# A change to a kernel

A Trainium2 kernel in Tile for eight cores. Each change is traced through the code before it is run; then its result is given, and at the end why.

## The inputs

From the reference program:

~~~python
kernel_name = 'mk_adj_preln_d2_adj_r2_c30c23'
~~~

The reference program's inputs, by name, type and shape, before any split over the cores:

~~~text
x: bfloat16 [8, 1024, 128]
adj: bfloat16 [1024, 1024]
L0_gnn_W: bfloat16 [128, 128]
L0_gnn_b_lin: bfloat16 [128]
L0_gnn_b: bfloat16 [128]
L1_gnn_Wc: bfloat16 [128, 128]
L1_gnn_bc: bfloat16 [128]
L1_gnn_g1: bfloat16 [128]
L1_gnn_be1: bfloat16 [128]
L1_gnn_Wq: bfloat16 [128, 128]
L1_gnn_Wk: bfloat16 [128, 128]
L1_gnn_Wv: bfloat16 [128, 128]
L1_gnn_Wo: bfloat16 [128, 128]
L1_gnn_bo: bfloat16 [128]
L1_gnn_g2: bfloat16 [128]
L1_gnn_be2: bfloat16 [128]
L1_gnn_W1: bfloat16 [128, 256]
L1_gnn_b1: bfloat16 [256]
L1_gnn_W2: bfloat16 [256, 128]
L1_gnn_b2: bfloat16 [128]
L1_gnn_g3: bfloat16 [128]
L1_gnn_be3: bfloat16 [128]
~~~

## The kernel

This version passes the check below. Lines that stand in the diff are not repeated here, as marked.

~~~python
# ... lines 1 to 6 stand in the diff
ALU = mybir.AluOpType
P = 128
# ... lines 9 to 18 stand in the diff
    nc = tc.nc
    out = outs[0]
# ... lines 21 to 139 stand in the diff
        nc.scalar.activation(out=V0[:, :, 0:128], in_=ps[:].rearrange("p (t d) -> p t d", t=NT), func=AF.Copy)
        xb = const("xb", [P, NT, D], F32)
        bb = const("bb", [P, D], F32)
# ... lines 143 to 224 stand in the diff
                nc.tensor.matmul(ps[:, hf * 512 : hf * 512 + 512], lhsT=hT[:, m * P : (m + 1) * P],
# ... lines 226 to 365 stand in the diff
~~~

## The check

Each version is built for the chip and then run in the instruction-level simulator with its race detector on. The run must end, and the outputs must be finite and agree with the reference within bounds. A version can fail by a data race, a semaphore race, a deadlock, NaN or inf, wrong values, a read of memory that it has not written, or a refusal by the build. The simulator fills memory that was never written with NaN and refuses most reads of bytes that still belong to an earlier tile. Tile gives a tile its slot at its first write; tiles of one tag take their slots in the order in which the code first writes them, while other ready work may be reordered; a deadlock over slots is found when the kernel is built. The race detector takes semaphore waits and drains, with what follows from them, as order. Queue order serves between TensorE's matmuls and transposes, except in the row-tile case below; on another engine it does not order a compute instruction's write after an earlier compute instruction's read, whatever the distance. It also counts as data races, when nothing orders them, two engines on one PSUM bank and 32-partition quadrant, reads included; two matmuls from different row tiles of one tiling mode into one bank and quadrant; and two Pool instructions in which different Q7 cores both read or both write the same 16 partitions, the cores being counted from each operand's start partition. A wait on an engine's compute instruction covers its earlier compute instructions. Most reads of SBUF or PSUM bytes last written under another tensor's name are refused, padding included.

## Change 1, to the kernel above

~~~diff
--- before.py
+++ after.py
@@ -1,6 +1,7 @@
 from concourse import bass, mybir
 from concourse.masks import make_identity
-from concourse.kernels.custom_comms.mesh import tile_mesh_allgather_device
+from concourse.libnrt import ArmIdentity
+from concourse.replica_groups import get_dma_mask_from_physical
 BF = mybir.dt.bfloat16
 F32 = mybir.dt.float32
 AF = mybir.ActivationFunctionType
@@ -9,10 +10,12 @@
 NT = 8
 N = 1024
 D = 128
+H = 4
 EPS = 1e-5
 L0_SHIFT = 50.0
-CHEB_STEPS = 6
-RHO = 0.65
+CHEB_STEPS = 4
+RHO = 0.6
+CHUNKS = ((0, 4), (4, 2), (6, 2))
 def input_shard_spec():
     return {"x": (("core_a", "core_b", "hbm"), None, None)}
 def kernel(tc, ins, outs):
@@ -21,119 +24,121 @@
     with (
         tc.tile_pool(name="const", bufs=1) as cp,
         tc.tile_pool(name="work", bufs=2) as wp,
-        tc.tile_pool(name="prob", bufs=3) as pp,
+        tc.tile_pool(name="prob", bufs=8) as pp,
         tc.tile_pool(name="small", bufs=4) as sp,
         tc.tile_pool(name="psS", bufs=2, space=bass.MemoryType.PSUM) as psS,
         tc.tile_pool(name="psB", bufs=4, space=bass.MemoryType.PSUM) as psB,
     ):
-        def S_ps():
-            return psS.tile([P, 1024], F32, name="ps_s", tag="s")
+        def S_ps(dt=F32):
+            return psS.tile([P, 1024], dt, name="ps_s", tag="s")
         def B_ps(shape=(P, 512), dt=F32):
             return psB.tile(list(shape), dt, name="ps_b", tag="b")
         def const(name, shape, dt=BF):
             return cp.tile(list(shape), dt, name=name)
+        x_sb = const("x_sb", [P, NT, D])
+        for c, (t0, nb) in enumerate(CHUNKS):
+            eng = nc.scalar if c == 0 else nc.sync
+            eng.dma_start(out=x_sb[:, t0 : t0 + nb], in_=ins["x"][0, t0 * P : (t0 + nb) * P].rearrange("(p t) d -> p t d", t=nb))
         nc.scalar.preload_act_table_set("natural_log_exp_and_others")
-        x_sb = const("x_sb", [P, NT, D])
-        xv = ins["x"][0].rearrange("(t p) d -> p t d", p=P)
-        nc.sync.dma_start(out=x_sb[:, 0:4], in_=xv[:, 0:4])
-        nc.scalar.dma_start(out=x_sb[:, 4:8], in_=xv[:, 4:8])
+        ident = const("ident", [P, P])
+        make_identity(nc, ident[:])
+        ones = const("ones", [P, P])
+        nc.vector.memset(ones[:], 1.0)
         W0 = const("W0", [P, D])
         nc.sync.dma_start(out=W0[:], in_=ins["L0_gnn_W"][:, :])
-        def col(name, key, dt=F32, eng=nc.gpsimd):
+        def col(name, key):
             n = ins[key].shape[0] // P
             raw = const(name + "_raw", [P, n])
-            eng.dma_start(out=raw[:], in_=ins[key][:].rearrange("(t p) -> p t", p=P))
-            t = const(name, [P, n], dt)
+            nc.sync.dma_start(out=raw[:], in_=ins[key][:].rearrange("(t p) -> p t", p=P))
+            t = const(name, [P, n], F32)
             nc.gpsimd.tensor_copy(out=t[:], in_=raw[:])
             return t
-        def row(name, key, eng=nc.gpsimd):
+        def row(name, key):
             t = const(name, [P, D])
-            eng.dma_start(out=t[:], in_=ins[key][:].partition_broadcast(P))
+            nc.sync.dma_start(out=t[:], in_=ins[key][:].partition_broadcast(P))
             return t
-        blin_c = col("blin_c", "L0_gnn_b_lin")
         A = const("A", [P, NT, N])
         for t in range(NT):
-            eng = (nc.sync, nc.scalar)[t % 2]
-            eng.dma_start(out=A[:, t], in_=ins["adj"][t * P : (t + 1) * P, :])
+            nc.sync.dma_start(out=A[:, t], in_=ins["adj"][t * P : (t + 1) * P, :])
+            if t == 0:
+                blin_c = col("blin_c", "L0_gnn_b_lin")
         blin_r = row("blin_r", "L0_gnn_b_lin")
         b_r = row("b_r", "L0_gnn_b")
         wts = {}
         for k in ("Wc", "Wq", "Wk", "Wv", "Wo"):
             wts[k] = const(k, [P, D])
             nc.sync.dma_start(out=wts[k][:], in_=ins["L1_gnn_" + k][:, :])
+        bc_r = row("bc_r", "L1_gnn_bc")
+        g1c = col("g1c", "L1_gnn_g1")
+        be1c = col("be1c", "L1_gnn_be1")
+        bo_r = row("bo_r", "L1_gnn_bo")
+        g2c = col("g2c", "L1_gnn_g2")
+        be2c = col("be2c", "L1_gnn_be2")
         W1 = const("W1", [P, 256])
         nc.sync.dma_start(out=W1[:], in_=ins["L1_gnn_W1"][:, :])
         W2 = const("W2", [P, 2, D])
         nc.sync.dma_start(out=W2[:], in_=ins["L1_gnn_W2"][:, :].rearrange("(t p) d -> p t d", p=P))
-        g1c = col("g1c", "L1_gnn_g1")
-        be1c = col("be1c", "L1_gnn_be1")
-        g2c = col("g2c", "L1_gnn_g2")
-        be2c = col("be2c", "L1_gnn_be2")
         b1c = col("b1c", "L1_gnn_b1")
-        bc_r = row("bc_r", "L1_gnn_bc")
-        bo_r = row("bo_r", "L1_gnn_bo")
         b2_r = row("b2_r", "L1_gnn_b2")
         g3_r = row("g3_r", "L1_gnn_g3")
         be3_r = row("be3_r", "L1_gnn_be3")
-        ident = const("ident", [P, P])
-        make_identity(nc, ident[:])
-        ones = const("ones", [P, P])
-        nc.vector.memset(ones[:], 1.0)
-        k1024 = const("k1024", [P, P])
-        nc.vector.memset(k1024[:], 1024.0)
         onesf = const("onesf", [P, P], F32)
         nc.vector.memset(onesf[:], 1.0)
+        mhalf = const("mhalf", [P, NT], F32)
+        nc.vector.memset(mhalf[:], -0.5)
+        sh_t = const("sh_t", [P, 1], F32)
+        nc.vector.memset(sh_t[:], -L0_SHIFT)
         eps_t = const("eps_t", [P, 1], F32)
         nc.vector.memset(eps_t[:], EPS)
-        sh_t = const("sh_t", [P, 1], F32)
-        nc.vector.memset(sh_t[:], -L0_SHIFT)
-        def ln_stats(src, nt):
+        def ln(dst, src, nt, rstd="act", sides=None):
             st = sp.tile([P, nt, 6], F32, name="st", tag=f"st{nt}")
+            mv = sp.tile([P, nt, 2], F32, name="mv", tag=f"mv{nt}")
             for t in range(nt):
-                nc.vector.bn_stats(out=st[:, t], in_=src[:, t])
-            d = sp.tile([P, nt], F32, name="d", tag=f"d{nt}")
-            nc.vector.tensor_tensor(out=d[:], in0=st[:, :, 1], in1=st[:, :, 4], op=ALU.subtract)
-            vs = sp.tile([P, nt], F32, name="vs", tag=f"vs{nt}")
-            nc.vector.tensor_tensor(out=vs[:], in0=st[:, :, 2], in1=st[:, :, 5], op=ALU.add)
-            q = sp.tile([P, nt], F32, name="q", tag=f"q{nt}")
-            nc.vector.scalar_tensor_tensor(out=q[:], in0=d[:], scalar=32.0, in1=d[:], op0=ALU.mult, op1=ALU.mult)
-            v = sp.tile([P, nt], F32, name="v", tag=f"v{nt}")
-            nc.vector.tensor_tensor(out=v[:], in0=vs[:], in1=q[:], op=ALU.add)
-            sm = sp.tile([P, nt], F32, name="sm", tag=f"sm{nt}")
-            nc.vector.tensor_tensor(out=sm[:], in0=st[:, :, 1], in1=st[:, :, 4], op=ALU.add)
-            lv = sp.tile([P, nt], F32, name="lv", tag=f"lv{nt}")
-            nc.scalar.activation(out=lv[:], in_=v[:], func=AF.Ln, bias=eps_t[:], scale=1.0 / D)
+                nc.vector.bn_stats(out=st[:, t], in_=src(t))
+            for t in range(nt):
+                nc.vector.bn_aggr(out=mv[:, t], in_=st[:, t])
             r = sp.tile([P, nt], F32, name="r", tag=f"r{nt}")
-            nc.scalar.activation(out=r[:], in_=lv[:], func=AF.Exp, scale=-0.5)
-            nmr = sp.tile([P, nt], F32, name="nmr", tag=f"nmr{nt}")
-            nc.vector.scalar_tensor_tensor(out=nmr[:], in0=sm[:], scalar=-0.5, in1=r[:], op0=ALU.mult, op1=ALU.mult)
-            return r, nmr
-        def ln_apply(dst, src, nt, r, nmr, func=AF.Identity, dve=()):
+            if rstd == "act":
+                lv = sp.tile([P, nt], F32, name="lv", tag=f"lv{nt}")
+                nc.scalar.activation(out=lv[:], in_=mv[:, :, 1], func=AF.Ln, bias=eps_t[:])
+                nc.scalar.activation(out=r[:], in_=lv[:], func=AF.Exp, scale=-0.5)
+            else:
+                ve = sp.tile([P, nt], F32, name="ve", tag=f"ve{nt}")
+                nc.vector.tensor_scalar(out=ve[:], in0=mv[:, :, 1], scalar1=EPS, scalar2=None, op0=ALU.add)
+                nc.gpsimd.tensor_tensor(out=r[:], in0=ve[:], in1=mhalf[:, 0:nt], op=ALU.pow)
             for t in range(nt):
-                if t in dve:
-                    nc.vector.tensor_scalar(out=dst[:, t], in0=src[:, t], scalar1=r[:, t : t + 1],
-                                            scalar2=nmr[:, t : t + 1], op0=ALU.mult, op1=ALU.add)
-                else:
-                    nc.scalar.activation(out=dst[:, t], in_=src[:, t], func=func,
-                                         scale=r[:, t : t + 1], bias=nmr[:, t : t + 1])
-        def transpose8(src, nt=8):
+                eng = nc.vector if sides is None else sides[t]
+                eng.tensor_scalar(out=dst(t), in0=src(t), scalar1=mv[:, t, 0:1], scalar2=r[:, t : t + 1],
+                                  op0=ALU.subtract, op1=ALU.mult)
+        def transposes(src, nt):
             ps = B_ps((P, nt * P), BF)
             for t in range(nt):
-                nc.tensor.transpose(ps[:, t * P : (t + 1) * P], src[:, t], ident[:])
+                nc.tensor.transpose(ps[:, t * P : (t + 1) * P], src(t), ident[:])
             return ps
-        xr = const("xr", [P, NT, D])
-        r0, nmr0 = ln_stats(x_sb, NT)
-        ln_apply(xr, x_sb, NT, r0, nmr0, AF.Relu)
+        def relu_to_cols(dst, ps, t0, nb, eng):
+            o = dst[:, t0 * P : (t0 + nb) * P].rearrange("d (p t) -> d t p", t=nb)
+            i = ps[:].rearrange("d (t p) -> d t p", t=nb)
+            if eng is nc.scalar:
+                nc.scalar.activation(out=o, in_=i, func=AF.Relu)
+            else:
+                nc.vector.tensor_scalar(out=o, in0=i, scalar1=0.0, scalar2=None, op0=ALU.max)
+        xz = const("xz", [P, NT, D])
         xrT = const("xrT", [P, N])
-        ps = transpose8(xr)
-        nc.vector.tensor_copy(out=xrT[:], in_=ps[:])
+        for t0, nb in ((0, 4), (4, 4)):
+            ln(lambda t: xz[:, t0 + t], lambda t: x_sb[:, t0 + t], 4)
+        for k, (t0, nb) in enumerate(CHUNKS):
+            relu_to_cols(xrT, transposes(lambda t: xz[:, t0 + t], nb), t0, nb, nc.scalar if k == 1 else nc.vector)
         hT = const("hT", [P, N])
         ps = S_ps()
         for hf in range(2):
-            nc.tensor.matmul(ps[:, hf * 512 : hf * 512 + 512], lhsT=W0[:], rhs=xrT[:, hf * 512 : hf * 512 + 512], start=True, stop=True)
-        nc.vector.tensor_scalar(out=hT[:], in0=ps[:], scalar1=blin_c[:, 0:1], scalar2=None, op0=ALU.add)
+            sl = slice(hf * 512, hf * 512 + 512)
+            nc.tensor.matmul(ps[:, sl], lhsT=W0[:], rhs=xrT[:, sl], start=True, stop=True)
+            if hf == 0:
+                nc.scalar.activation(out=hT[:, sl], in_=ps[:, sl], func=AF.Identity, bias=blin_c[:])
+            else:
+                nc.vector.tensor_scalar(out=hT[:, sl], in0=ps[:, sl], scalar1=blin_c[:], scalar2=None, op0=ALU.add)
         V0 = const("V0", [P, NT, 129])
-        nc.vector.memset(V0[:, :, 128:129], 1.0)
+        nc.gpsimd.memset(V0[:, :, 128:129], 1.0)
         ps = S_ps()
         for t in range(NT):
             nc.tensor.matmul(ps[:, t * P : (t + 1) * P], lhsT=xrT[:, t * P : (t + 1) * P], rhs=W0[:], start=True, stop=True)
@@ -143,82 +148,95 @@
         nc.gpsimd.tensor_tensor(out=bb[:], in0=blin_r[:], in1=b_r[:], op=ALU.add)
         nc.gpsimd.tensor_tensor(out=xb[:], in0=x_sb[:], in1=bb[:].unsqueeze(1).broadcast_to([P, NT, D]), op=ALU.add)
         AT = const("AT", [P, NT, N])
+        dps = B_ps((P, 2 * NT))
         for t in range(NT):
             ps = B_ps((P, N), BF)
             for j in range(NT):
                 nc.tensor.transpose(ps[:, j * P : (j + 1) * P], A[:, t, j * P : (j + 1) * P], ident[:])
             src = ps[:].rearrange("p (j i) -> p j i", j=NT)
             dst = AT[:, :, t * P : (t + 1) * P]
-            if t % 2:
+            if t % 3 == 2:
+                nc.scalar.activation(out=dst, in_=src, func=AF.Copy)
+            else:
                 nc.vector.tensor_copy(out=dst, in_=src)
-            else:
-                nc.scalar.activation(out=dst, in_=src, func=AF.Copy)
+            for j in range(NT):
+                nc.tensor.matmul(dps[:, NT + j : NT + j + 1], lhsT=A[:, t, j * P : (j + 1) * P], rhs=ones[:, 0:1],
+                                 start=(t == 0 and j == 0), stop=(t == NT - 1), skip_group_check=True)
+            for j in range(NT):
+                nc.tensor.matmul(dps[:, t : t + 1], lhsT=AT[:, j, t * P : (t + 1) * P], rhs=ones[:, 0:1],
+                                 start=False, stop=(j == NT - 1), skip_group_check=True)
         S = const("S", [P, NT, N])
-        for t in range(NT):
-            eng = nc.gpsimd if t in (3, 6) else nc.vector
-            eng.tensor_tensor(out=S[:, t], in0=A[:, t], in1=AT[:, t], op=ALU.add)
+        e = const("e", [P, NT])
+        E = const("E", [P, NT, P])
+        cs = const("cs", [P, 2], F32)
+        nmu4 = const("four_mu", [P, 1], F32)
         def matvec(M, v):
             ps = B_ps((P, NT))
-            for i in range(NT):
-                for j in range(NT):
+            for j in range(NT):
+                for i in range(NT):
                     nc.tensor.matmul(ps[:, i : i + 1], lhsT=M[:, j, i * P : (i + 1) * P], rhs=v[:, j : j + 1],
-                                     start=(j == 0), stop=(j == NT - 1))
+                                     start=(j == 0 and i == 0), stop=(j == NT - 1), skip_group_check=True)
             return ps
-        deg = matvec(AT, ones)
-        e = const("e", [P, NT])
-        nc.vector.tensor_scalar(out=e[:], in0=deg[:], scalar1=0.0, scalar2=None, op0=ALU.is_equal)
-        E = const("E", [P, NT, P])
+        with tc.high_priority():
+            dsb = sp.tile([P, 2 * NT], F32, name="dsb", tag="dsb")
+            nc.vector.tensor_copy(out=dsb[:], in_=dps[:])
+            ub = sp.tile([P, NT], BF, name="ub", tag="ub")
+            nc.vector.tensor_tensor(out=ub[:], in0=dsb[:, 0:NT], in1=dsb[:, NT:], op=ALU.add)
+            nc.vector.tensor_scalar(out=e[:], in0=dsb[:, 0:NT], scalar1=0.0, scalar2=None, op0=ALU.is_equal)
+            tot = B_ps((P, NT))
+            nc.tensor.matmul(tot[:], lhsT=ones[:], rhs=ub[:], start=True, stop=True)
+            tr = sp.tile([P, 1], F32, name="tr", tag="tr")
+            nc.vector.tensor_reduce(out=tr[:], in_=tot[:], axis=mybir.AxisListType.X, op=ALU.add)
+            nc.vector.tensor_scalar(out=tr[:], in0=tr[:], scalar1=RHO / N, scalar2=1e-6, op0=ALU.mult, op1=ALU.max)
+            nc.vector.reciprocal(out=cs[:, 0:1], in_=tr[:])
+            nc.vector.tensor_scalar(out=cs[:, 1:2], in0=cs[:, 0:1], scalar1=2.0, scalar2=None, op0=ALU.mult)
+            v_prev = ones[:, 0:NT]
+            v_cur = sp.tile([P, NT], BF, name="vk", tag="vk")
+            nc.vector.tensor_scalar(out=v_cur[:], in0=ub[:], scalar1=cs[:, 0:1], scalar2=None, op0=ALU.mult)
+            for t in (6, 7, 0, 1, 2, 3, 4, 5):
+                eng = nc.gpsimd if t > 5 else nc.vector
+                eng.tensor_tensor(out=S[:, t], in0=A[:, t], in1=AT[:, t], op=ALU.add)
+            for k in range(CHEB_STEPS - 1):
+                u = matvec(S, v_cur)
+                v_new = sp.tile([P, NT], BF, name="vk", tag="vk")
+                nc.vector.scalar_tensor_tensor(out=v_new[:], in0=u[:], scalar=cs[:, 1:2], in1=v_prev, op0=ALU.mult, op1=ALU.subtract)
+                v_prev, v_cur = v_cur[:], v_new
+            u = matvec(S, v_cur)
+            pr = sp.tile([P, 3, NT], F32, name="pr", tag="pr")
+            us = sp.tile([P, NT], F32, name="us", tag="us")
+            nc.vector.tensor_copy(out=us[:], in_=u[:])
+            nc.vector.tensor_tensor(out=pr[:, 0], in0=v_cur[:], in1=v_cur[:], op=ALU.mult)
+            nc.vector.tensor_tensor(out=pr[:, 1], in0=us[:], in1=v_cur[:], op=ALU.mult)
+            nc.vector.tensor_tensor(out=pr[:, 2], in0=us[:], in1=us[:], op=ALU.mult)
+            dots = B_ps((P, 3 * NT))
+            nc.tensor.matmul(dots[:], lhsT=onesf[:], rhs=pr[:].rearrange("p a b -> p (a b)"), start=True, stop=True)
+            dd = const("dd", [P, 3], F32)
+            nc.vector.tensor_reduce(out=dd[:], in_=dots[:].rearrange("p (a b) -> p a b", a=3), axis=mybir.AxisListType.X, op=ALU.add)
+            mu = const("mu", [P, 2], F32)
+            nc.vector.reciprocal(out=mu[:, 0:1], in_=dd[:, 0:1])
+            nc.vector.tensor_scalar(out=mu[:, 0:1], in0=mu[:, 0:1], scalar1=dd[:, 1:2], scalar2=2e-8, op0=ALU.mult, op1=ALU.add)
+            nc.vector.reciprocal(out=mu[:, 1:2], in_=mu[:, 0:1])
+            nc.vector.tensor_scalar(out=nmu4[:], in0=mu[:, 1:2], scalar1=4.0, scalar2=None, op0=ALU.mult)
         nc.gpsimd.tensor_tensor(out=E[:], in0=ident[:].unsqueeze(1).broadcast_to([P, NT, P]),
                                 in1=e[:].unsqueeze(2).broadcast_to([P, NT, P]), op=ALU.mult)
-        u = matvec(S, ones)
-        ub = sp.tile([P, NT], BF, name="ub", tag="ub")
-        nc.vector.tensor_copy(out=ub[:], in_=u[:])
-        tot = B_ps((P, NT))
-        nc.tensor.matmul(tot[:], lhsT=ones[:], rhs=ub[:], start=True, stop=True)
-        tr = sp.tile([P, 1], F32, name="tr", tag="tr")
-        nc.vector.tensor_reduce(out=tr[:], in_=tot[:], axis=mybir.AxisListType.X, op=ALU.add)
-        cs = const("cs", [P, 2], F32)
-        nc.vector.tensor_scalar(out=tr[:], in0=tr[:], scalar1=RHO / N, scalar2=1e-6, op0=ALU.mult, op1=ALU.max)
-        nc.vector.reciprocal(out=cs[:, 0:1], in_=tr[:])
-        nc.vector.tensor_scalar(out=cs[:, 1:2], in0=cs[:, 0:1], scalar1=2.0, scalar2=None, op0=ALU.mult)
-        v_prev = ones[:, 0:NT]
-        v_cur = sp.tile([P, NT], BF, name="vk", tag="vk")
-        nc.vector.tensor_scalar(out=v_cur[:], in0=ub[:], scalar1=cs[:, 0:1], scalar2=None, op0=ALU.mult)
-        for k in range(CHEB_STEPS - 1):
-            u = matvec(S, v_cur)
-            v_new = sp.tile([P, NT], BF, name="vk", tag="vk")
-            nc.vector.scalar_tensor_tensor(out=v_new[:], in0=u[:], scalar=cs[:, 1:2], in1=v_prev, op0=ALU.mult, op1=ALU.subtract)
-            v_prev, v_cur = v_cur[:], v_new
-        u = matvec(S, v_cur)
-        pr = sp.tile([P, 3, NT], F32, name="pr", tag="pr")
-        us = sp.tile([P, NT], F32, name="us", tag="us")
-        nc.vector.tensor_copy(out=us[:], in_=u[:])
-        nc.vector.tensor_tensor(out=pr[:, 0], in0=v_cur[:], in1=v_cur[:], op=ALU.mult)
-        nc.vector.tensor_tensor(out=pr[:, 1], in0=us[:], in1=v_cur[:], op=ALU.mult)
-        nc.vector.tensor_tensor(out=pr[:, 2], in0=us[:], in1=us[:], op=ALU.mult)
-        dots = B_ps((P, 3 * NT))
-        nc.tensor.matmul(dots[:], lhsT=onesf[:], rhs=pr[:].rearrange("p a b -> p (a b)"), start=True, stop=True)
-        dd = sp.tile([P, 3], F32, name="dd", tag="dd")
-        nc.vector.tensor_reduce(out=dd[:], in_=dots[:].rearrange("p (a b) -> p a b", a=3), axis=mybir.AxisListType.X, op=ALU.add)
-        mu = const("mu", [P, 2], F32)
-        nc.vector.reciprocal(out=mu[:, 0:1], in_=dd[:, 0:1])
-        nc.vector.tensor_scalar(out=mu[:, 0:1], in0=mu[:, 0:1], scalar1=dd[:, 1:2], scalar2=2e-8, op0=ALU.mult, op1=ALU.add)
-        nc.vector.reciprocal(out=mu[:, 1:2], in_=mu[:, 0:1])
-        four_mu = const("four_mu", [P, 1], F32)
-        nc.vector.tensor_scalar(out=four_mu[:], in0=mu[:, 1:2], scalar1=4.0, scalar2=None, op0=ALU.mult)
+        def nat(t):
+            t0, nb = next((a, b) for a, b in CHUNKS if a <= t < a + b)
+            return bass.ds(t0 * P + t - t0, P, step=nb)
         def colsum(V, w):
             ps = B_ps((P, w))
             for t in range(NT):
-                nc.tensor.matmul(ps[:], lhsT=ones[:], rhs=V[:, t, 0:w], start=(t == 0), stop=(t == NT - 1))
+                nc.tensor.matmul(ps[:], lhsT=ones[:], rhs=V(t), start=(t == 0), stop=(t == NT - 1))
             return ps
         vs0 = const("vs0", [P, 129])
-        ps = colsum(V0, 129)
+        ps = colsum(lambda t: V0[:, t], 129)
         nc.vector.tensor_copy(out=vs0[:], in_=ps[:])
         av = [B_ps((P, 3 * 129)) for _ in range(3)]
         def av_slice(i):
             return av[i // 3][:, (i % 3) * 129 : (i % 3) * 129 + 129]
-        for i in range(NT):
-            nc.tensor.matmul(av_slice(i), lhsT=E[:, i], rhs=vs0[:], start=(i % 3 == 0), stop=False, skip_group_check=True)
+        En = const("En", [P, NT, P])
+        for t0, nb in CHUNKS:
+            nc.gpsimd.tensor_copy(out=En[:, t0 : t0 + nb].rearrange("q t p -> q (t p)").rearrange("q (t p) -> q t p", t=nb),
+                                  in_=E[:, t0 : t0 + nb].rearrange("q t p -> q (t p)").rearrange("q (p t) -> q t p", t=nb))
         for m in range(NT):
             ps = S_ps()
             for hf in range(2):
@@ -226,140 +244,170 @@
                                  rhs=hT[:, hf * 512 : hf * 512 + 512], start=True, stop=True)
             pe = pp.tile([P, N], BF, name="pe", tag="pe")
             nc.scalar.activation(out=pe[:], in_=ps[:], func=AF.Exp, bias=sh_t[:])
-            pm = pp.tile([P, N], BF, name="pm", tag="pm")
+            pm = pp.tile([P, N], BF, name="pm", tag="pm", bufs=3)
             nc.vector.tensor_tensor(out=pm[:], in0=pe[:], in1=AT[:, m], op=ALU.mult)
             for i in range(NT):
-                nc.tensor.matmul(av_slice(i), lhsT=pm[:, i * P : (i + 1) * P], rhs=V0[:, m],
-                                 start=False, stop=(m == NT - 1), skip_group_check=True)
+                nc.tensor.matmul(av_slice(i), lhsT=pm[:, nat(i)], rhs=V0[:, m],
+                                 start=(m == 0 and i % 3 == 0), stop=False, skip_group_check=True)
+        for i in range(NT):
+            nc.tensor.matmul(av_slice(i), lhsT=En[:, i], rhs=vs0[:], start=False, stop=True, skip_group_check=True)
         y = const("y", [P, NT, D], F32)
+        rs = const("rs", [P, NT], F32)
         for i in range(NT):
             a = av_slice(i)
-            rs = sp.tile([P, 1], F32, name="rs", tag="rs")
-            nc.vector.reciprocal(out=rs[:], in_=a[:, 128:129])
-            nc.vector.scalar_tensor_tensor(out=y[:, i], in0=a[:, 0:128], scalar=rs[:], in1=xb[:, i], op0=ALU.mult, op1=ALU.add)
-        hx = const("hx", [P, NT, D])
-        r1, nmr1 = ln_stats(y, NT)
-        ln_apply(hx, y, NT, r1, nmr1, AF.Relu)
+            nc.vector.reciprocal(out=rs[:, i : i + 1], in_=a[:, 128:129])
+            nc.vector.scalar_tensor_tensor(out=y[:, i], in0=a[:, 0:128], scalar=rs[:, i : i + 1], in1=xb[:, i], op0=ALU.mult, op1=ALU.add)
         hxT = const("hxT", [P, N])
-        ps = transpose8(hx)
-        nc.vector.tensor_copy(out=hxT[:], in_=ps[:])
-        xpT = const("xpT", [P, N])
+        yz = const("yz", [P, NT, D])
+        for k, (t0, nb) in enumerate(((0, 4), (4, 4))):
+            ln(lambda t: yz[:, t0 + t], lambda t: y[:, t0 + t], 4)
+        for k, (t0, nb) in enumerate(CHUNKS):
+            relu_to_cols(hxT, transposes(lambda t: yz[:, t0 + t], nb), t0, nb, nc.scalar if k == 0 else nc.vector)
+        G = const("G", [P, NT, D])
+        Gb = const("Gb", [P, NT, D])
         ps = S_ps()
         for hf in range(2):
-            for t in range(NT):
-                nc.tensor.matmul(ps[:, hf * 512 : hf * 512 + 512], lhsT=hx[:, t], rhs=AT[:, t, hf * 512 : hf * 512 + 512],
-                                 start=(t == 0), stop=(t == NT - 1))
-        nc.vector.scalar_tensor_tensor(out=xpT[:], in0=ps[:], scalar=four_mu[:], in1=hxT[:], op0=ALU.mult, op1=ALU.subtract)
-        def bias4(ps, r):
-            nc.tensor.matmul(ps[:], lhsT=ident[:], rhs=r[:].unsqueeze(1).broadcast_to([P, 4, D]), start=True, stop=False)
+            for t in range(hf * 4, hf * 4 + 4):
+                nc.tensor.matmul(ps[:, t * P : (t + 1) * P], lhsT=hxT[:, t * P : (t + 1) * P], rhs=wts["Wc"][:], start=True, stop=True)
+            src = ps[:, hf * 512 : hf * 512 + 512].rearrange("p (t d) -> p t d", t=4)
+            if hf == 0:
+                nc.scalar.activation(out=G[:, 0:4], in_=src, func=AF.Copy)
+            else:
+                nc.vector.tensor_copy(out=G[:, 4:8], in_=src)
+            nc.vector.tensor_tensor(out=Gb[:, hf * 4 : hf * 4 + 4], in0=src, in1=bc_r[:].unsqueeze(1).broadcast_to([P, 4, D]), op=ALU.subtract)
         x1T = const("x1T", [P, N])
+        qT = const("qT", [P, N])
+        kT = const("kT", [P, N])
+        V = const("V", [P, NT, H, 33])
+        nc.gpsimd.memset(V[:, :, :, 32:33], 1.0)
         for hf in range(2):
             sl = slice(hf * 512, hf * 512 + 512)
             ps = B_ps()
-            bias4(ps, bc_r)
-            for t in range(4):
-                i = hf * 4 + t
-                nc.tensor.matmul(ps[:, t * P : (t + 1) * P], lhsT=xpT[:, i * P : (i + 1) * P], rhs=wts["Wc"][:], start=False, stop=(t == 3))
-            p4 = ps[:].rearrange("p (t d) -> p t d", t=4)
-            r, nmr = ln_stats(p4, 4)
+            for i in range(4):
+                for t in range(NT):
+                    nc.tensor.matmul(ps[:, i * P : (i + 1) * P], lhsT=AT[:, t, (hf * 4 + i) * P : (hf * 4 + i + 1) * P], rhs=G[:, t],
+                                     start=(t == 0), stop=(t == NT - 1))
+            h = wp.tile([P, 4, D], F32, name="h", tag="h")
+            nc.vector.scalar_tensor_tensor(out=h[:].rearrange("p t d -> p (t d)"), in0=ps[:], scalar=nmu4[:],
+                                           in1=Gb[:, hf * 4 : hf * 4 + 4].rearrange("p t d -> p (t d)"), op0=ALU.mult, op1=ALU.subtract)
             z = wp.tile([P, 4, D], BF, name="z", tag="z")
-            ln_apply(z, p4, 4, r, nmr, dve=(0, 1))
-            zt = transpose8(z, 4)
+            ln(lambda t: z[:, t], lambda t: h[:, t], 4)
+            zt = transposes(lambda t: z[:, t], 4)
             hr = wp.tile([P, 512], BF, name="hr", tag="hr")
             nc.scalar.activation(out=hr[:], in_=zt[:], func=AF.Relu, scale=g1c[:], bias=be1c[:])
             nc.vector.tensor_tensor(out=x1T[:, sl], in0=hr[:], in1=hxT[:, sl], op=ALU.add)
-        qT = const("qT", [P, N])
-        kT = const("kT", [P, N])
-        for hf in range(2):
-            sl = slice(hf * 512, hf * 512 + 512)
             ps = B_ps()
             nc.tensor.matmul(ps[:], lhsT=wts["Wk"][:], rhs=x1T[:, sl], start=True, stop=True)
             nc.scalar.activation(out=kT[:, sl], in_=ps[:], func=AF.Copy)
             ps = B_ps()
             nc.tensor.matmul(ps[:], lhsT=wts["Wq"][:], rhs=x1T[:, sl], start=True, stop=True)
             nc.vector.tensor_copy(out=qT[:, sl], in_=ps[:])
-        V = const("V", [P, NT, D])
-        for hf in range(2):
             ps = B_ps()
             for t in range(4):
                 i = hf * 4 + t
                 nc.tensor.matmul(ps[:, t * P : (t + 1) * P], lhsT=x1T[:, i * P : (i + 1) * P], rhs=wts["Wv"][:], start=True, stop=True)
-            nc.vector.tensor_copy(out=V[:, hf * 4 : hf * 4 + 4], in_=ps[:].rearrange("p (t d) -> p t d", t=4))
-        vsum = const("vsum", [P, D])
-        ps = colsum(V, D)
+            nc.vector.tensor_copy(out=V[:, hf * 4 : hf * 4 + 4, :, 0:32], in_=ps[:].rearrange("p (t h d) -> p t h d", t=4, h=H))
+        vsum = const("vsum", [P, H * 33])
+        ps = colsum(lambda t: V[:, t].rearrange("p h d -> p (h d)"), H * 33)
         nc.vector.tensor_copy(out=vsum[:], in_=ps[:])
-        fin = const("fin", [P, NT, D])
         yb = const("yb", [P, NT, D], F32)
         nc.gpsimd.tensor_tensor(out=yb[:], in0=y[:], in1=be3_r[:].unsqueeze(1).broadcast_to([P, NT, D]), op=ALU.add)
         scale = 1.0 / (32.0 ** 0.5)
-        for hf in range(2):
-            sl = slice(hf * 512, hf * 512 + 512)
-            OT = B_ps()
-            SM = B_ps()
-            Eh = E[:, hf * 4 : hf * 4 + 4].rearrange("p t i -> p (t i)")
-            nc.tensor.matmul(OT[:], lhsT=vsum[:], rhs=Eh, start=True, stop=False, skip_group_check=True)
-            for _ in range(1):
-                nc.tensor.matmul(SM[:], lhsT=k1024[:], rhs=Eh, start=True, stop=False, skip_group_check=True)
+        every = [const(f"every{c}", [P, 8, nb * D]) for c, (_, nb) in enumerate(CHUNKS)]
+        fin = [const(f"fin{c}", [P, nb * D]) for c, (_, nb) in enumerate(CHUNKS)]
+        def attention(c, mid=None):
+            t0, nb = CHUNKS[c]
+            w = nb * P
+            hg = 1024 // w
+            sl = slice(t0 * P, t0 * P + w)
+            acc = [B_ps((P, 2, H, 33)) for _ in range(nb // 2)]
             for m in range(NT):
-                pm = pp.tile([P, 4, 512], BF, name="pm1", tag="pm1")
-                for hp in range(2):
+                pm = pp.tile([P, H, w], BF, name="pm1", tag=f"pm1_{nb}", bufs=3)
+                for g in range(H // hg):
                     ps = S_ps()
-                    for k in range(2):
-                        h = hp * 2 + k
-                        nc.tensor.matmul(ps[:, k * 512 : k * 512 + 512], lhsT=kT[32 * h : 32 * h + 32, m * P : (m + 1) * P],
+                    for k in range(hg):
+                        h = g * hg + k
+                        nc.tensor.matmul(ps[:, k * w : k * w + w], lhsT=kT[32 * h : 32 * h + 32, m * P : (m + 1) * P],
                                          rhs=qT[32 * h : 32 * h + 32, sl], start=True, stop=True)
                     pe = pp.tile([P, 1024], BF, name="pe", tag="pe")
                     nc.scalar.activation(out=pe[:], in_=ps[:], func=AF.Exp, scale=scale)
-                    nc.vector.tensor_tensor(out=pm[:, hp * 2 : hp * 2 + 2], in0=pe[:].rearrange("p (k n) -> p k n", k=2),
-                                            in1=AT[:, m, sl].unsqueeze(1).broadcast_to([P, 2, 512]), op=ALU.mult)
-                last = m == NT - 1
-                for h in range(4):
-                    nc.tensor.matmul(OT[32 * h : 32 * h + 32, :], lhsT=V[:, m, 32 * h : 32 * h + 32], rhs=pm[:, h],
-                                     start=False, stop=last, skip_group_check=True)
-                for h in range(4):
-                    nc.tensor.matmul(SM[32 * h : 32 * h + 32, :], lhsT=ones[:, 0:32], rhs=pm[:, h],
-                                     start=False, stop=last, skip_group_check=True)
-            rec = wp.tile([P, 512], F32, name="rec", tag="rec")
-            nc.vector.reciprocal(out=rec[:], in_=SM[:])
-            on = wp.tile([P, 512], BF, name="on", tag="on")
-            nc.vector.tensor_tensor(out=on[:], in0=OT[:], in1=rec[:], op=ALU.mult)
-            ps = B_ps()
-            bias4(ps, bo_r)
-            for t in range(4):
-                i = hf * 4 + t
-                o = ps[:, t * P : (t + 1) * P]
-                nc.tensor.matmul(o, lhsT=x1T[:, i * P : (i + 1) * P], rhs=ident[:], start=False, stop=False)
-                nc.tensor.matmul(o, lhsT=on[:, t * P : (t + 1) * P], rhs=wts["Wo"][:], start=False, stop=(t == 3))
-            p4 = ps[:].rearrange("p (t d) -> p t d", t=4)
-            r, nmr = ln_stats(p4, 4)
-            z = wp.tile([P, 4, D], BF, name="z", tag="z")
-            ln_apply(z, p4, 4, r, nmr, dve=(0, 1))
-            zt = transpose8(z, 4)
-            x2T = wp.tile([P, 512], BF, name="x2T", tag="x2T")
+                    nc.vector.tensor_tensor(out=pm[:, g * hg : (g + 1) * hg], in0=pe[:].rearrange("p (k n) -> p k n", k=hg),
+                                            in1=AT[:, m, sl].unsqueeze(1).broadcast_to([P, hg, w]), op=ALU.mult)
+                for h in range(H):
+                    for b in range(nb):
+                        nc.tensor.matmul(acc[b // 2][:, b % 2, h], lhsT=pm[:, h, b * P : (b + 1) * P], rhs=V[:, m, h],
+                                         start=(m == 0 and h == 0 and b % 2 == 0), stop=False, skip_group_check=True)
+                if mid is not None and m == 1:
+                    mid()
+            for b in range(nb):
+                nc.tensor.matmul(acc[b // 2][:, b % 2].rearrange("p h d -> p (h d)"), lhsT=E[:, t0 + b], rhs=vsum[:],
+                                 start=False, stop=True, skip_group_check=True)
+            return acc
+        def ffn_in(c, acc, rstd="act"):
+            t0, nb = CHUNKS[c]
+            w = nb * P
+            on = wp.tile([P, nb, H, 32], BF, name="on", tag=f"on{nb}")
+            for k, a in enumerate(acc):
+                rec = sp.tile([P, 2, H], F32, name="rec", tag="rec")
+                nc.vector.reciprocal(out=rec[:], in_=a[:, :, :, 32])
+                nc.vector.tensor_tensor(out=on[:, 2 * k : 2 * k + 2], in0=a[:, :, :, 0:32],
+                                        in1=rec[:].unsqueeze(3).broadcast_to([P, 2, H, 32]), op=ALU.mult)
+            ot = transposes(lambda t: on[:, t].rearrange("p h d -> p (h d)"), nb)
+            onT = wp.tile([P, w], BF, name="onT", tag=f"onT{nb}")
+            nc.vector.tensor_copy(out=onT[:], in_=ot[:])
+            ps = B_ps((P, w))
+            nc.tensor.matmul(ps[:], lhsT=ident[:], rhs=bo_r[:].unsqueeze(1).broadcast_to([P, nb, D]), start=True, stop=False)
+            for t in range(nb):
+                nc.tensor.matmul(ps[:, t * P : (t + 1) * P], lhsT=x1T[:, (t0 + t) * P : (t0 + t + 1) * P], rhs=ident[:], start=False, stop=False)
+            for t in range(nb):
+                nc.tensor.matmul(ps[:, t * P : (t + 1) * P], lhsT=onT[:, t * P : (t + 1) * P], rhs=wts["Wo"][:], start=False, stop=(t == nb - 1))
+            z = wp.tile([P, nb, D], BF, name="z2", tag=f"z2{nb}")
+            ln(lambda t: z[:, t], lambda t: ps[:, t * P : (t + 1) * P], nb, rstd)
+            zt = transposes(lambda t: z[:, t], nb)
+            x2T = wp.tile([P, w], BF, name="x2T", tag=f"x2T{c}", bufs=1)
             nc.vector.tensor_scalar(out=x2T[:], in0=zt[:], scalar1=g2c[:], scalar2=be2c[:], op0=ALU.mult, op1=ALU.add)
+            return x2T
+        def ffn_out(c, x2T):
+            t0, nb = CHUNKS[c]
+            w = nb * P
+            gl = wp.tile([P, 2, w], BF, name="gl", tag=f"gl{c}", bufs=1)
             ps = S_ps()
             for j in range(2):
-                nc.tensor.matmul(ps[:, j * 512 : j * 512 + 512], lhsT=W1[:, j * P : (j + 1) * P], rhs=x2T[:], start=True, stop=True)
-            gl = wp.tile([P, 2, 512], BF, name="gl", tag="gl")
+                nc.tensor.matmul(ps[:, j * 512 : j * 512 + w], lhsT=W1[:, j * P : (j + 1) * P], rhs=x2T[:], start=True, stop=True)
+                nc.scalar.activation(out=gl[:, j], in_=ps[:, j * 512 : j * 512 + w], func=AF.Gelu, bias=b1c[:, j : j + 1])
+            ps = B_ps((P, w))
+            nc.tensor.matmul(ps[:], lhsT=ident[:], rhs=b2_r[:].unsqueeze(1).broadcast_to([P, nb, D]), start=True, stop=False)
+            for t in range(nb):
+                nc.tensor.matmul(ps[:, t * P : (t + 1) * P], lhsT=x2T[:, bass.ds(t, P, step=nb)], rhs=ident[:], start=False, stop=False)
             for j in range(2):
-                nc.scalar.activation(out=gl[:, j], in_=ps[:, j * 512 : j * 512 + 512], func=AF.Gelu, bias=b1c[:, j : j + 1])
-            ps = B_ps()
-            bias4(ps, b2_r)
-            for t in range(4):
-                o = ps[:, t * P : (t + 1) * P]
-                nc.tensor.matmul(o, lhsT=x2T[:, t * P : (t + 1) * P], rhs=ident[:], start=False, stop=False)
-                for j in range(2):
-                    nc.tensor.matmul(o, lhsT=gl[:, j, t * P : (t + 1) * P], rhs=W2[:, j], start=False, stop=(t == 3 and j == 1))
-            p4 = ps[:].rearrange("p (t d) -> p t d", t=4)
-            r, nmr = ln_stats(p4, 4)
-            z3 = wp.tile([P, 4, D], BF, name="z3", tag="z3")
-            ln_apply(z3, p4, 4, r, nmr, dve=(0, 1))
-            zg = wp.tile([P, 4, D], BF, name="zg", tag="zg")
-            nc.vector.tensor_tensor(out=zg[:], in0=z3[:], in1=g3_r[:].unsqueeze(1).broadcast_to([P, 4, D]), op=ALU.mult)
-            nc.vector.tensor_tensor(out=fin[:, hf * 4 : hf * 4 + 4], in0=zg[:], in1=yb[:, hf * 4 : hf * 4 + 4], op=ALU.add)
-        every = const("every", [P, 8, NT * D])
-        tile_mesh_allgather_device(tc, every[:], fin[:].rearrange("p t d -> p (t d)"), "R p f -> S p R f",
-                                   replica_groups=[list(range(8))])
-        for r in range(8):
-            eng = (nc.sync, nc.scalar)[r % 2]
-            eng.dma_start(out=out[r].rearrange("(t p) d -> p t d", p=P), in_=every[:, r].rearrange("p (t d) -> p t d", t=NT))
+                for t in range(nb):
+                    nc.tensor.matmul(ps[:, t * P : (t + 1) * P], lhsT=gl[:, j, bass.ds(t, P, step=nb)], rhs=W2[:, j],
+                                     start=False, stop=(t == nb - 1 and j == 1))
+            z3 = wp.tile([P, nb, D], BF, name="z3", tag=f"z3{nb}")
+            ln(lambda t: z3[:, t], lambda t: ps[:, t * P : (t + 1) * P], nb, "pool")
+            zg = wp.tile([P, nb, D], BF, name="zg", tag=f"zg{nb}")
+            nc.vector.tensor_tensor(out=zg[:], in0=z3[:], in1=g3_r[:].unsqueeze(1).broadcast_to([P, nb, D]), op=ALU.mult)
+            nc.vector.tensor_tensor(out=fin[c][:].rearrange("p (t d) -> p t d", t=nb), in0=zg[:], in1=yb[:, t0 : t0 + nb], op=ALU.add)
+        held = {}
+        o0 = attention(0)
+        o1 = attention(1, mid=lambda: held.setdefault(0, ffn_in(0, o0)))
+        o2 = attention(2, mid=lambda: held.setdefault(1, ffn_in(1, o1)))
+        with tc.high_priority():
+            held[2] = ffn_in(2, o2, "pool")
+        for c in range(3):
+            ffn_out(c, held[c])
+        phys = {ArmIdentity(k, n=128).logical: k for k in range(128)}
+        with tc.collective(replica_groups=[list(range(8))], shared_outs=[t[:] for t in every], sems=3) as cc:
+            for arm in tc.SwitchCoreId([mybir.EngineType.Pool, mybir.EngineType.SP], n=128):
+                rank = arm.logical % 8
+                dst = ArmIdentity(phys[arm.logical - rank], n=128)
+                peers = [phys[arm.logical - rank + k] for k in range(8)]
+                landed = sum(get_dma_mask_from_physical(k, dst.pa.phys).bit_count() for k in peers)
+                for c, (t0, nb) in enumerate(CHUNKS):
+                    cc.remote_dma(every[c][:, rank], fin[c][:], remote_sem=cc.sems[c], pid=dst.pa.pnc, routing_id=dst.pa.rid,
+                                  dma_engine_mask=get_dma_mask_from_physical(arm.pa.phys, dst.pa.phys))
+                if rank == 0:
+                    for c, (t0, nb) in enumerate(CHUNKS):
+                        cc.wait_inc(cc.sems[c], landed, acquire=[every[c][:]])
+                        nc.sync.dma_start(out=out[:, t0 * P : (t0 + nb) * P].rearrange("r (p t) d -> p r (t d)", t=nb),
+                                          in_=every[c][:])
~~~

### Trace

1. Hunks in order, no judgement yet.
- Imports and constants: `tile_mesh_allgather_device` goes; `ArmIdentity` and `get_dma_mask_from_physical` come. `CHEB_STEPS` 6→4, `RHO` 0.65→0.6, and `CHUNKS = ((0, 4), (4, 2), (6, 2))`.
- Pools and loads: `prob` bufs 3→8; x is loaded per chunk as `(p t)`; loads move to sync. `ln`, `transposes` and `relu_to_cols` are rewritten.
- Adjacency: `dps` collects row and column sums; `matvec` loops are swapped; `S`, the Chebyshev steps and `mu` go under `high_priority`.
- Layer 0: strided `nat(i)`, `En`, and `En` matmuls moved last.
- Layer 1: `G`, `Gb`; `V` becomes [P,8,4,33]; `attention(c)`, `ffn_in`, `ffn_out` per chunk, with scores at `k * w`.
- Output: `cc.remote_dma` to rank 0 on three semaphores, then `wait_inc` and a sync DMA.

2. Layouts. x row `t0*128 + p*nb + t` sits on partition p, slot `t0+t`. `relu_to_cols` writes through `"d (p t) -> d t p"`, so column `t0*128 + p*nb + t` receives it and `xrT` is in natural order. For chunk 1, t=0, p=1: row 512+2 and column 514, matching. `hT`, `V0` and `AT` are natural. `nat(5)` starts at 4*128+1=513 with step 2, so `y[:, 5]` is back in chunk layout beside `xb[:, 5]`. `ffn_out` uses `bass.ds(t, P, step=nb)` before adding `yb`, again chunk layout. The output view is `"r (p t) d -> p r (t d)"`. The orders agree.

3. Does `En` pick the right row? Its column (t,p) is E's flat column `p*nb+t`. E has one nonzero per column, and every row of `vs0` is the same column sum since `lhsT=ones`. The product is therefore e of the wanted node times `vs0`.

4. Accumulation bits in `dps`. The first matmul has `start=(t == 0 and j == 0)`; it clears the bank's bits. Columns 9 to 15 and column t then start with `start=False`, find clear bits and overwrite, and later ones add. The Trainium skill's PSUM page states this: a first-flag matmul clears the bits of the whole 2 KiB bank on the quadrants written, and unflagged ones overwrite where clear. `matvec` with `start=(j == 0 and i == 0)` works the same way, as does `av_slice` with `i % 3 == 0` at m=0. For `acc`, `start=(m == 0 and h == 0 and b % 2 == 0)`: b=1, h=0 follows b=0, h=0, and finds clear bits. Sums hold.

5. PSUM slots: two S tiles of 4 KiB are 4 banks, and four B tiles are 4 banks, 8 in all. In the AT loop `dps` holds one B slot and the transposes rotate over three. Three `av` tiles leave one, and nothing else of tag `b` is first written before they finish. In `attention(1)` at m=1: `o0` holds 2 and the new `acc` 1. `ffn_in(0, o0)` writes `ot` into the fourth after both `on` writes have read `o0`, so two slots come free for `ps` and `zt`. In `attention(2)`, `o1` and `acc` hold 2. No slot cycle appears.

6. SBUF: A, AT and S are 48 KiB, `every` 16, `pe` 16, `pm` 6, `pm1_4` 12, `pm1_2` 6, three 4 KiB fp32 tensors 12, and some twenty 2 KiB tiles 40. With smaller items the total stays below about 208 KiB.

7. The graph convolution: before, `4mu*(hx AT) - hx` was multiplied by `Wc`, then bias added. Now `h = 4mu*(AT^T G) - (G - bc)`, algebraically equal. Scalar and vector both read the bank of `ps` at hf=0; both reads are of one tile, so the framework's bank tracking serialises two engines on it. `bc_r` is in SBUF, hence only one PSUM input for the vector instruction.

8. Score matmuls in `attention(0)`. Here nb=4, w=512, hg=1024//512=2. For g=0, k=0 uses `kT[0:32]`, row tile 0, and writes `ps[:, 0:512]`, bytes 0..2047, the tile's first bank. k=1 uses `kT[32:64]`, row tile 32, and writes `ps[:, 512:1024]`, the second bank. One row tile per bank, all four quadrants since M=128. The next use of that S slot, two tiles later, must wait for the scalar `Exp` that read it, and that wait covers the matmuls. So chunk 0 is ordered.

9. Do chunks 1 and 2 keep that property? Now w=256, hg=1024//256=4, H//hg=1, and one group covers all heads. The line is
`nc.tensor.matmul(ps[:, k * w : k * w + w], lhsT=kT[32 * h : 32 * h + 32, m * P : (m + 1) * P], ...)`.
- k=0, h=0: partitions 0..31, bytes 0..1023, bank 0.
- k=1, h=1: partitions 32..63, bytes 1024..2047, bank 0.
- k=2, h=2: partitions 64..95, bytes 2048..3071, bank 1.
- k=3, h=3: partitions 96..127, bytes 3072..4095, bank 1.
Each output has M=128 and hence covers quadrants 0 to 3. Row tiles 0 and 32 write one bank and quadrant back to back; so do 64 and 96.

10. Could something order the pair? Between k=0 and k=1 there is no other instruction in the loop; the `Exp` comes after all four. The columns are disjoint, so there is no data dependency, and both are on TensorE, where only queue order holds. The Trainium skill's TensorE page says matmuls in distinct row groups run concurrently, and its PSUM page says different row tiles may not access the same bank at the same time, with software left to synchronise; collision costs an error or silently wrong sums. The framework serialises two engines on a bank, not two row-tile writes. Both operands start at 32h with K=32, and both outputs have M=128, so both are of one tiling mode. Removed code used `k * 512` always, one bank per head, so the property was lost here. It happens at m=0 through 7 in chunks 1 and 2, on every schedule. The check counts exactly this as a data race.

11. Remaining places, briefly. `acc` matmuls use K=128 and a single row tile, so no such pair. `ffn_out` writes `ps[:, j * 512 : j * 512 + w]`, one bank per j with full K. `V`'s ones column is written by the gpsimd memset before `colsum` reads 132 columns, so no unwritten byte is read. Gpsimd `pow` takes `ve` and `mhalf`, both SBUF fp32 and both written; the Trainium skill does not say whether that op is accepted there. For the collective, each rank sends three pieces to rank 0, and each `wait_inc` acquires the matching `every[c]`; the details of `landed` rest on unseen library code. Fewer Chebyshev steps could cost accuracy, which cannot be settled on paper.

12. Weighing: layout, slots and accumulation close. The step 9 collision is certain on every schedule, while the builder's view of `pow`, the collective and the eigenvalue accuracy are only open. The forecast is that the build will go through and the race detector will report the score matmuls of chunk 1, heads 0 and 1 into one PSUM bank.

Verdict before the run: it fails with a data race (chance of passing: 5 in 100).

### Result

The version failed with a data race.

~~~text
concourse.bass_interp.WorkerRaceCondition: Worker process crashed during simulation: 1 (exit code 1), 2 (exit code 1), 3 (exit code 1), 4 (exit code 1), 5 (exit code 1), 6 (exit code 1), 7 (exit code 1), 8 (exit code 1)
Worker 1 raised bass_rust.PsumBankConflict: PSUM bank conflict (core 0): PE WRITE(ps_s_1431) and the earlier PE WRITE(ps_s_1431) both use PSUM bank 2, partitions 0-31, and nothing orders them: the earlier instruction is PE instruction #1633 and engine PE is only synchronized with PE instructions through #1595. PSUM collision: two Tensor Engine matmuls from different row tiles (stationary operands at SBUF partitions 0 and 32, tiling mode 32x128) write the same PSUM bank quadrant (partitions 0-127 and 0-127) without ordering. The PE array runs different row tiles of one tiling mode concurrently; [cut]
Prior Instruction I-1432 :  PE Matmult wait:S[Activation_88]>=46 out=[dt.float32@ps_s_1431_set:[[1024, 128], [1, 256]]] in=[dt.bfloat16@qT_1020_set+512:[[1024, 32], [1, 256]], dt.bfloat16@kT_1021_set:[[1024, 32], [1, 128]]] start_tensor_calc=True stop_tensor_calc=True tile_size=(32, 128) tile_position=(0, 0) ldweights=False  layer=timed_kernel
Current Instruction I-1433 :  PE Matmult out=[dt.float32@ps_s_1431_set+256:[[1024, 128], [1, 256]]] in=[dt.bfloat16@qT_1020_set+33280:[[1024, 32], [1, 256]], dt.bfloat16@kT_1021_set+32768:[[1024, 32], [1, 128]]] start_tensor_calc=True stop_tensor_calc=True tile_size=(32, 128) tile_position=(32, 0) ldweights=False  layer=timed_kernel
Prior Instruction Traceback:
File "kernel.py", line 393, in kernel
o1 = attention(1, mid=lambda: held.setdefault(0, ffn_in(0, o0)))
File "kernel.py", line 330, in attention
nc.tensor.matmul(ps[:, k * w : k * w + w], lhsT=kT[32 * h : 32 * h + 32, m * P : (m + 1) * P],
~~~

## Trying a fix

Step 9 found this. I-1432 and I-1433 are its k=0 and k=1 at m=0: offset +256 is `k * w`, in bank 2, with row tiles 0 and 32. The repair needs one bank per head, so two heads per two-bank S tile, chunk 2 included.

~~~diff
--- before.py
+++ after.py
@@ -319,5 +319,5 @@
             t0, nb = CHUNKS[c]
             w = nb * P
-            hg = 1024 // w
+            hg = 2
             sl = slice(t0 * P, t0 * P + w)
             acc = [B_ps((P, 2, H, 33)) for _ in range(nb // 2)]
@@ -328,8 +328,9 @@
                     for k in range(hg):
                         h = g * hg + k
-                        nc.tensor.matmul(ps[:, k * w : k * w + w], lhsT=kT[32 * h : 32 * h + 32, m * P : (m + 1) * P],
+                        nc.tensor.matmul(ps[:, k * 512 : k * 512 + w], lhsT=kT[32 * h : 32 * h + 32, m * P : (m + 1) * P],
                                          rhs=qT[32 * h : 32 * h + 32, sl], start=True, stop=True)
-                    pe = pp.tile([P, 1024], BF, name="pe", tag="pe")
-                    nc.scalar.activation(out=pe[:], in_=ps[:], func=AF.Exp, scale=scale)
+                    pe = pp.tile([P, hg * w], BF, name="pe", tag="pe")
+                    nc.scalar.activation(out=pe[:].rearrange("p (k n) -> p k n", k=hg),
+                                         in_=ps[:].rearrange("p (k n) -> p k n", k=hg)[:, :, 0:w], func=AF.Exp, scale=scale)
                     nc.vector.tensor_tensor(out=pm[:, g * hg : (g + 1) * hg], in0=pe[:].rearrange("p (k n) -> p k n", k=hg),
                                             in1=AT[:, m, sl].unsqueeze(1).broadcast_to([P, hg, w]), op=ALU.mult)
~~~

Each score bank now has one row tile per S tile, and its reuse waits for the `Exp` that followed both matmuls. `Exp` reads only the w columns written per bank, and `pe` holds exactly those. Chunks 1 and 2 take two S tiles per m, within the same slots and space. The remaining risk is what the race hid: the gather to rank 0 and the accuracy of four Chebyshev steps. A pass is likely. Chance of passing: 80 in 100.

The patched version passed the check.

The run confirms that one row tile per bank in each score tile clears the reported race, and nothing hidden behind it failed; the patched version was not run on a chip. The patch cures the fault. It gives up the four-head packing: in chunks 1 and 2 each key block now takes two S tiles and two `Exp` instructions, and half of each S tile stays unused. No other printed place needs mending.

## Why change 1 failed

Two matmuls from different row tiles of one tiling mode that write one PSUM bank and quadrant need an order beyond the queue, even at disjoint columns. The Trainium skill's PSUM page leaves that order to software. Before the change, `k * 512` kept these lines safe by giving each head of a tile its own bank.

The fault is real on a chip: the same page gives error 1004, measured for such collisions at four or more fp32 columns, and these matmuls write 256.

The trace in hindsight. Steps 9 and 10 decided it and hold; the "bank 0" of step 9 is counted from the start of the tile.

Step 3 is false in "E has one nonzero per column": E is `ident` times `e`, and `e` comes from `is_equal` with 0.0, so a column has at most one nonzero, and none where the degree is not zero. The conclusion drawn there survives.

The lines behind step 11's doubts over `pow`, the collective and the Chebyshev steps stand unchanged in the patched version, which passed, so the check accepts them; the collective still rests on library code that is not printed.

To carry over. When a change repacks small-K matmuls more densely into PSUM, list for each 2 KiB bank the start partitions of the stationary operands: two different row tiles of one tiling mode writing one bank and quadrant need more than TensorE queue order, even at disjoint columns.
